# A change to a kernel

A Trainium2 kernel in raw Bass. Each change is traced through the code before it is run; then its result is given, and at the end why.

## The inputs

The reference program's inputs, by name, type and shape:

~~~text
x: float32 [8, 2048, 128]
adj: float32 [8, 2048, 2048]
L0_gnn_W: float32 [128, 128]
L0_gnn_b: float32 [128]
L1_gnn_WQ: float32 [128, 128]
L1_gnn_WK: float32 [128, 128]
L1_gnn_p: float32 [128]
L2_gnn_weight: float32 [128, 128]
L2_gnn_bias: float32 [128]
L3_gnn_W: float32 [128, 128]
L3_gnn_b: float32 [128]
~~~

## The kernel

This version passes the check below. Parts that the changes do not touch are left out, as marked.

~~~python
import concourse.bass as bass
from concourse import mybir
from contextlib import ExitStack
import numpy as np
F32 = mybir.dt.float32
F16 = mybir.dt.float16
BF16 = mybir.dt.bfloat16
I32 = mybir.dt.int32
ALU = mybir.AluOpType
ACT = mybir.ActivationFunctionType
AX = mybir.AxisListType
P = 128
BANK = 512
QUAD = 32
EPS = 1e-5
NEG_INF = -1e22
# ... lines 17 to 22 stand in the diff
    B, N, D = x.shape
    T = N // P
    CHUNKS = N // BANK
    PER = BANK // P
    STEPS = T // PER
    GROUPS = QUAD
    assert D == P and T % 2 == 0
    N_ACT = 12
    KIND = ["D"] * GROUPS
    for a in range(N_ACT):
        KIND[(a * GROUPS + GROUPS - 2) // N_ACT] = "A"
    N_OF = {k: KIND.count(k) for k in "AD"}
    RANK = [KIND[:g].count(KIND[g]) for g in range(GROUPS)]
    assert N_OF["A"] == N_ACT
    RING = 2
    assert N_OF["A"] % RING == 0 and N_OF["D"] % RING == 0
    TURN_ADJ = 2 * T
    TURN_PROJ = STEPS // 2
    TURN_ATT = 2 * T
    TURN_PER = TURN_ADJ + TURN_PROJ * 4 + TURN_ATT
    ACC_HALF = STEPS // 2
    ACC_PER = [8 * ACC_HALF + T, 8 * ACC_HALF]
    adj_turned = nc.dram_tensor("adj_turned", (B * T, P, N), F32, kind="Internal").ap()
    with ExitStack() as ctx:
        def sb(name, shape, dt=F32):
            return ctx.enter_context(nc.sbuf_tensor(name, shape, dt))
        def sem(name):
            return ctx.enter_context(nc.semaphore(name))
        big = sb("big", [P, T, N])
        ring = {"D": big[:, 0:4 * RING, :], "A": big[:, 4 * RING:8 * RING, :]}
        assert 8 * RING <= T
        xin = sb("xin", [P, T, D])
        xatt = sb("xatt", [P, T, D])
        supp = sb("supp", [P, T, D])
        q_f32 = sb("q_f32", [P, N])
        q_pair = sb("q_pair", [P, N])
# ... lines 59 to 64 stand in the diff
        x_turned = sb("x_turned", [P, 2, BANK])
        agg = sb("agg", [P, PER, D])
        pre = sb("pre", [P, PER, D])
        ident = sb("ident", [P, P])
        w_raw = sb("w_raw", [P, P])
        w_sb = {n: sb("w_" + n, [P, P]) for n in ("l0", "q", "k", "l2", "l3")}
        bias = {n: sb("bias_" + n, [P, P]) for n in ("l0", "l2", "l3")}
        p_col = sb("p_col", [P, 1])
        p_abs = sb("p_abs", [P, 1])
        p_sign = sb("p_sign", [P, 1])
        sign_window = sb("sign_window", [P, 2 * QUAD - 1])
        unit_window = sb("unit_window", [P, 2 * QUAD - 1], BF16)
        minus_half = sb("minus_half", [P, T])
# ... lines 78 to 84 stand in the diff
        deg_sum = sb("deg_sum", [P, 3, T])
        dis = sb("dis", [P, 3, T])
        stats = sb("stats", [P, PER, 6])
# ... lines 88 to 99 stand in the diff
        row_sum = sb("row_sum", [P, 1])
        row_inv = sb("row_inv", [P, 1])
        att_pre = sb("att_pre", [P, D])
        att_stats = sb("att_stats", [P, 6])
        att_mom = sb("att_mom", [P, 2])
        att_var = sb("att_var", [P, 1])
        att_rstd = sb("att_rstd", [P, 1])
        score = ctx.enter_context(nc.psum_tensor("score", [P, CHUNKS, BANK], F32))
        turn = [ctx.enter_context(nc.psum_tensor(f"turn{i}", [P, BANK], F32)) for i in range(2)]
        acc = [ctx.enter_context(nc.psum_tensor(f"acc{i}", [P, BANK], F32)) for i in range(2)]
        w0_loaded = sem("w0_loaded")
        weights_loaded = sem("weights_loaded")
        wait_carried = sem("wait_carried")
        ident_cleared = sem("ident_cleared")
        ident_ready = sem("ident_ready")
# ... lines 115 to 128 stand in the diff
        acc_free = [sem(f"acc{k}_free") for k in range(2)]
        tile_stored = sem("tile_stored")
        tiles_back = [sem(f"tiles_back{s}") for s in range(STEPS)]
        degree_step = sem("degree_step")
        degrees_ready = sem("degrees_ready")
        roots_ready = sem("roots_ready")
        residual_biased = sem("residual_biased")
        pre_ready = sem("pre_ready")
        stats_ready = sem("stats_ready")
        moments_ready = sem("moments_ready")
        variance_ready = sem("variance_ready")
# ... lines 140 to 147 stand in the diff
        rows_ready = {"D": sem("vector_rows_ready"), "A": sem("scalar_rows_ready")}
        rows_used = {"D": sem("vector_rows_used"), "A": sem("scalar_rows_used")}
        scores_read = sem("scores_read")
        mask_loaded = sem("mask_loaded")
        mask_ready = sem("mask_ready")
        bank_scored = sem("bank_scored")
        row_max_ready = sem("row_max_ready")
        neg_max_ready = sem("neg_max_ready")
        exp_ready = sem("exp_ready")
        row_inv_ready = sem("row_inv_ready")
        att_stats_ready = sem("att_stats_ready")
# ... lines 159 to 161 left out
        att_output = sem("att_output")
        block = ctx.enter_context(nc.Block())
        AHEAD = 1
        GRAPH = 3
        LI = {"layer0": 0, "layer2": 1, "layer3": 2}
        def turn_use(b, stage, i=0):
            at = {"adj": 0, "proj0": TURN_ADJ, "qk": TURN_ADJ + TURN_PROJ,
                  "att": TURN_ADJ + 2 * TURN_PROJ, "proj2": TURN_ADJ + 2 * TURN_PROJ + TURN_ATT,
                  "proj3": TURN_ADJ + 3 * TURN_PROJ + TURN_ATT}[stage]
            return b * TURN_PER + i + at
        def acc_use(b, stage, k, i=0):
            h, a = ACC_HALF, T if k == 0 else 0
            at = {"proj0": 0, "layer0": h, "qk": 2 * h, "att": 4 * h, "proj2": 4 * h + a,
                  "layer2": 5 * h + a, "proj3": 6 * h + a, "layer3": 7 * h + a}[stage]
            return b * ACC_PER[k] + i + at
        def scored(blocks):
            return blocks * N_OF[KIND[-1]] + RING
        def step_of(b, stage, s):
            return b * (GRAPH * STEPS) + (LI[stage] * STEPS + s)
        def settle(engine):
            engine.sem_inc(wait_carried, 1)
        TURN_AT = {4 + 4 * c: c for c in range(CHUNKS)}
# ... lines 184 to 189 stand in the diff
            block_of(b, 0, False)
            with engine.Fori(1, T) as t:
                block_of(b, t, True)
            tail(b)
        @block.sync
        def _(sp):
            sp.dma_start(w_raw[:], w0).then_inc(w0_loaded, 16)
            for n, v in (("q", wq), ("k", wk), ("l2", w2), ("l3", w3)):
                sp.dma_start(w_sb[n][:], v).then_inc(weights_loaded, 16)
            sp.dma_start(p_col[:], p.rearrange("(d a) -> d a", a=1)).then_inc(weights_loaded, 16)
            for n, v in (("l0", b0), ("l2", b2), ("l3", b3)):
                sp.dma_start(bias[n][:], v.rearrange("(a d) -> a d", a=1).broadcast_to([P, D])) \
# ... lines 202 to 207 stand in the diff
                with sp.Fori(0, T) as t:
                    sp.dma_start(xin[:, bass.ds(t, 1), :].rearrange("p a f -> p (a f)"), nodes[b * T + t]) \
                        .then_inc(xin_loaded, 16)
                sp.wait_ge(rows_used[KIND[-1]], scored(b * T))
                for i in range(RAW):
                    sp.dma_start(raw[i][:], rows[b * T + i]).then_inc(raw_loaded[i], 16)
            def store_tiles(b, h):
                for i in range(RAW):
                    for k in range(2):
                        sp.wait_ge(turn_free[k], turn_use(b, "adj", h * (2 * RAW) + (2 * i + 2)) + AHEAD)
                    settle(sp)
                    sp.dma_start(adj_turned[b * T + h * RAW + i], big[:, bass.ds(h * RAW + i, 1), :]) \
                        .then_inc(tile_stored, 16)
            def next_rows(b, h, i):
                sp.wait_ge(turn_full[1], turn_use(b, "adj", h * (2 * RAW) + (2 * (i - RAW) + 2)))
                settle(sp)
                sp.wait_ge(raw_abs_summed, b * T + h * RAW + (i - RAW + 1))
                sp.wait_ge(raw_summed, b * T + h * RAW + (i - RAW + 1))
                settle(sp)
                sp.dma_start(raw[i][:], rows[b * T + h * RAW + i]).then_inc(raw_loaded[i], 16)
            def store_output(b, s):
                sp.wait_ge(layer_output, step_of(b, "layer3", s) + 1)
                sp.dma_start(out[b, s * BANK:(s + 1) * BANK, :].rearrange("(t p) f -> p t f", p=P),
                             xatt[:, s * PER:(s + 1) * PER, :]).then_inc(out_stored, 16)
            def masks_and_tiles(b):
                with sp.Fori(0, T) as t:
                    sp.wait_ge(turn_full[1], turn_use(b, "att", t * 2))
                    sp.dma_start(att[:], rows[b * T + t]).then_inc(mask_loaded, 16)
                sp.wait_ge(tile_stored, b * (16 * T) + 16 * T)
                sp.wait_ge(rows_used[KIND[-1]], scored(b * T + T))
                settle(sp)
# ... lines 239 to 244 stand in the diff
                    next_rows(0, h, i)
                store_tiles(0, h - 1)
# ... lines 247 to 252 stand in the diff
                        next_rows(b + 1, h, i)
                    store_output(b, h - 1)
                    next_rows(b + 1, h, RAW - 1)
                    store_tiles(b + 1, h - 1)
                store_output(b, STEPS - 1)
                store_tiles(b + 1, T // RAW - 1)
            masks_and_tiles(B - 1)
            for s in range(STEPS):
                store_output(B - 1, s)
            sp.wait_ge(out_stored, B * STEPS * 16 + AHEAD)
        @block.gpsimd
        def _(pool):
            pool.memset(ident[:], 0.0).then_inc(ident_cleared, 1)
            pool.wait_ge(ident_cleared, 1)
# ... lines 267 to 272 stand in the diff
                    pool.wait_ge(turn_full[k], turn_use(b, proj, TURN_PROJ))
                for s in range(STEPS):
                    for j in range(PER):
                        t = s * PER + j
                        ins = pool.tensor_tensor(xs[:, t, :], xs[:, t, :], bias[name][:], ALU.add)
                    ins.then_inc(residual_biased, 1)
                for s in range(STEPS):
                    w = step_of(b, stage, s) + 1
                    pool.wait_ge(moments_ready, w)
                    settle(pool)
# ... lines 283 to 292 stand in the diff
                pool.tensor_scalar(att_var[:], att_mom[:, 1:2], EPS, None, ALU.add).then_inc(att_variance_ready, 1)
# ... lines 294 to 308 stand in the diff
            if k == 0:
                return nc.vector.tensor_copy(dst, turn[0][:])
            return nc.scalar.activation(dst, turn[1][:], ACT.Copy)
        def turn_tiles(eng, k, b, h, i):
            for j, c in enumerate((k, k + 2)):
                eng.wait_ge(turn_full[k], turn_use(b, "adj", h * (2 * RAW) + (2 * i + j + 1)))
                copy_turn(k, big[:, bass.ds(h * RAW + i, 1), c * BANK:(c + 1) * BANK].rearrange("p a n -> p (a n)")) \
                    .then_inc(turn_free[k], 1)
        def scale_support(k, b, li, s):
            for j in range(PER):
                t = s * PER + j
                dst, src, by = supp[:, t, :], acc[k][:, j * P:(j + 1) * P], dis[:, li, t:t + 1]
                if k == 0:
                    ins = nc.vector.tensor_scalar(dst, src, by, None, ALU.mult)
                else:
                    ins = nc.scalar.activation(dst, src, ACT.Copy, scale=by)
            ins.then_inc(acc_free[k], 1)
        def project(eng, k, b, proj, li, free_waits):
            for j in range(STEPS // 2):
                eng.wait_ge(turn_full[k], turn_use(b, proj, j + 1))
                copy_turn(k, x_turned[:, k, :]).then_inc(turn_free[k], 1)
                if j == 0:
                    free_waits()
                eng.wait_ge(acc_full[k], acc_use(b, proj, k, j + 1))
                scale_support(k, b, li, 2 * j + k)
        @block.scalar
        def _(act):
            act.wait_ge(weights_loaded, 16 * 8)
# ... lines 337 to 344 stand in the diff
            def exponentials(n):
                act.wait_ge(neg_max_ready, n)
                nc.scalar.activation(att[:], att[:], ACT.Exp, bias=neg_max[:], accum_out=row_sum[:]).then_inc(exp_ready, 1)
            def copy_weights(b, t, c):
                k = c % 2
                act.wait_ge(turn_full[k], turn_use(b, "att", t * 2 + (c // 2 + 1)))
                nc.scalar.activation(att_turned[:, k, :], turn[k][:], ACT.Copy).then_inc(turn_free[k], 1)
            def att_block(b, t, before):
                n = b * T + t
                for g in range(GROUPS):
                    if before and g == EXP_AT:
# ... lines 356 to 358 left out
                    if KIND[g] == "A":
                        act.wait_ge(rows_used["A"], n * N_OF["A"] + (RANK[g] + 1))
                        for u in range(P // QUAD):
                            ins = nc.scalar.activation(ring["A"][:, RANK[g] % RING * 4 + u, :], q_f32[:], ACT.Relu,
                                                       bias=k_f32[:, bass.ds(t * P + (QUAD * u + g), 1)])
                        ins.then_inc(rows_ready["A"], 1)
            def att_tail(b):
                exponentials(b * T + T)
                for c in (1, 3):
                    copy_weights(b, T - 1, c)
            def turn_block(b, h, i):
                act.wait_ge(raw_loaded[i], b * (16 * T // RAW) + h * 16 + 16)
# ... lines 371 to 376 stand in the diff
                for g in range(STEPS):
                    if g < 2:
                        act.wait_ge(turn_full[1], turn_use(b, "qk", g + 1))
# ... lines 380 to 393 stand in the diff
                project(act, 1, b, "proj3", 2, lambda: act.wait_ge(layer_output, step_of(b, "layer3", 0)))
                if more:
                    for t in range(T):
                        turn_block(b + 1, t // RAW, t % RAW)
                act.wait_ge(acc_full[1], acc_use(b, "layer3", 1, ACC_HALF))
            with act.Fori(0, T // RAW) as h:
                for i in range(RAW):
                    turn_block(0, h, i)
            with act.Fori(0, B - 1) as b:
                batch(b, True)
            batch(B - 1, False)
        @block.vector
# ... lines 406 to 415 stand in the diff
                    dve.wait_ge(acc_free[1], acc_use(b, stage, 1) + AHEAD)
                k = s % 2
                w = step_of(b, stage, s) + 1
                left = acc_use(b, stage, k, s // 2 + 1)
                dve.wait_ge(acc_full[k], left)
                src = acc[k][:].rearrange("p (j f) -> p j f", j=PER)
                if stage != "layer3":
                    nc.vector.tensor_tensor(agg[:], src, supp[:, s * PER:(s + 1) * PER, :], ALU.add) \
                        .then_inc(acc_free[k], 1)
                    dve.wait_ge(acc_free[k], left + AHEAD)
                    src = agg
                dve.wait_ge(residual_biased, w)
                for j in range(PER):
                    t = s * PER + j
                    ins = nc.vector.scalar_tensor_tensor(out=pre[:, j, :], in0=src[:, j, :],
                                                         scalar=dis[:, li, t:t + 1], in1=xs[:, t, :],
                                                         op0=ALU.mult, op1=ALU.add)
                if stage == "layer3":
                    ins.then_inc(acc_free[k], 1)
                    dve.wait_ge(acc_free[k], left + AHEAD)
                else:
                    ins.then_inc(pre_ready, 1)
                    dve.wait_ge(pre_ready, b * (2 * STEPS) + (li * STEPS + s + 1))
                for j in range(PER):
                    ins = nc.vector.bn_stats(stats[:, j, :], pre[:, j, :])
                ins.then_inc(stats_ready, 1)
                dve.wait_ge(stats_ready, w)
                settle(dve)
                for j in range(PER):
                    ins = nc.vector.bn_aggr(moments[:, j, :], stats[:, j, :])
                ins.then_inc(moments_ready, 1)
                dve.wait_ge(rstd_ready, w)
                for j in range(PER):
                    ins = nc.vector.tensor_scalar(xs[:, s * PER + j, :], pre[:, j, :], moments[:, j, 0:1],
                                                  rstd[:, j:j + 1], ALU.subtract, ALU.mult)
                ins.then_inc(layer_output, 1)
                dve.wait_ge(layer_output, w)
# ... lines 453 to 458 stand in the diff
                    if c < CHUNKS - 1:
                        dve.wait_ge(bank_scored, n * (CHUNKS - 1) + (c + 2 - CHUNKS))
                    else:
                        dve.wait_ge(rows_used[KIND[-1]], scored(n))
                    settle(dve)
                    part = att[:, c * BANK:(c + 1) * BANK]
                    nc.vector.tensor_tensor_reduce(out=part, in0=score[:, c, :], in1=part,
                                                   scale=1.0, scalar=-3.0e38, op0=ALU.add, op1=ALU.max,
                                                   accum_out=bank_max[:, c:c + 1]).then_inc(scores_read, 1)
                dve.wait_ge(scores_read, n * CHUNKS + CHUNKS)
                nc.vector.tensor_reduce(row_max[:], bank_max[:], AX.X, ALU.max).then_inc(row_max_ready, 1)
                dve.wait_ge(row_max_ready, n)
                nc.vector.tensor_scalar(neg_max[:], row_max[:], -1.0, None, ALU.mult).then_inc(neg_max_ready, 1)
            def copy_weights(b, t, c):
                dve.wait_ge(turn_full[0], turn_use(b, "att", t * 2 + (c // 2 + 1)))
                copy_turn(0, att_turned[:, 0, :]).then_inc(turn_free[0], 1)
            def norm_inputs(b, t):
                n = b * T + t + 1
                dve.wait_ge(exp_ready, n)
                nc.vector.reciprocal(row_inv[:], row_sum[:]).then_inc(row_inv_ready, 1)
                dve.wait_ge(row_inv_ready, n)
                dve.wait_ge(att_output, b * T + t + AHEAD)
                dve.wait_ge(acc_full[0], acc_use(b, "att", 0, t + 1))
                nc.vector.scalar_tensor_tensor(out=att_pre[:], in0=acc[0][:, 0:D], scalar=row_inv[:],
                                               in1=xin[:, bass.ds(t, 1), :].rearrange("p a f -> p (a f)"),
                                               op0=ALU.mult, op1=ALU.add).then_inc(acc_free[0], 1)
                dve.wait_ge(acc_free[0], acc_use(b, "att", 0, t + 1) + AHEAD)
                nc.vector.bn_stats(att_stats[:], att_pre[:]).then_inc(att_stats_ready, 1)
                dve.wait_ge(att_stats_ready, n)
                settle(dve)
                nc.vector.bn_aggr(att_mom[:], att_stats[:]).then_inc(att_moments_ready, 1)
            def att_out(b, t):
                dve.wait_ge(att_rstd_ready, b * T + t + 1)
                nc.vector.tensor_scalar(xatt[:, bass.ds(t, 1), :].rearrange("p a f -> p (a f)"), att_pre[:],
                                        att_mom[:, 0:1], att_rstd[:], ALU.subtract, ALU.mult).then_inc(att_output, 1)
            def att_block(b, t, before):
                n = b * T + t
                for g in range(GROUPS):
                    if before and g == NORM_AT:
# ... lines 498 to 503 stand in the diff
                            if before and (g, u) == MASKED_AT:
                                masked_scores(n)
                            ins = nc.vector.tensor_scalar(ring["D"][:, RANK[g] % RING * 4 + u, :], q_pair[:],
                                                          k_pair[:, bass.ds(t * P + (QUAD * u + g), 1)], None, ALU.max)
                        ins.then_inc(rows_ready["D"], 1)
            def att_tail(b):
                masked_scores(b * T + T)
                for c in (0, 2):
                    copy_weights(b, T - 1, c)
                norm_inputs(b, T - 1)
                att_out(b, T - 1)
# ... lines 515 to 530 stand in the diff
                dve.wait_ge(degree_step, b * 3 + 1)
                nc.vector.scalar_tensor_tensor(out=diag_fix[:, 0, :], in0=diag[:], scalar=-1.0, in1=diag[:],
                                               op0=ALU.mult, op1=ALU.max)
                nc.vector.scalar_tensor_tensor(out=diag_fix[:, 1, :], in0=diag_one[:], scalar=-1.0, in1=diag_one[:],
                                               op0=ALU.mult, op1=ALU.max).then_inc(degree_step, 1)
                dve.wait_ge(degree_step, b * 3 + 2)
                nc.vector.tensor_tensor(diag_more[:], diag_fix[:, 1, :], diag_fix[:, 0, :], ALU.subtract) \
                    .then_inc(degree_step, 1)
# ... lines 539 to 544 stand in the diff
                graph_layer(b, "layer0", xin)
                for g in range(STEPS):
                    if g < 2:
# ... lines 548 to 587 stand in the diff
                project(dve, 0, b, "proj2", 1, lambda: None)
                graph_layer(b, "layer2", xatt)
                project(dve, 0, b, "proj3", 2, lambda: None)
                for s in range(STEPS):
                    if more:
                        for t in turned_beside(s):
                            turn_block(b + 1, t // RAW, t % RAW)
                        if s == STEPS - 1:
                            turn_block(b + 1, T // RAW - 1, RAW - 1)
                            degrees(b + 1)
                    layer_step(b, "layer3", xatt, s)
            with dve.Fori(0, T // RAW) as h:
                for i in range(RAW):
                    turn_block(0, h, i)
            degrees(0)
            with dve.Fori(0, B - 1) as b:
                batch(b, True)
            batch(B - 1, False)
        @block.tensor
        def _(pe):
            for k in range(2):
                pe.sem_inc(turn_free[k], AHEAD)
                pe.sem_inc(acc_free[k], AHEAD)
# ... lines 611 to 624 stand in the diff
                    ins = nc.tensor.transpose(turn[k][:, j * P:(j + 1) * P], src(j), ident[:])
                ins.then_inc(turn_full[k], 1)
            def project(b, stage, xs, arrived, multiply):
                def turn_step(g):
                    arrived(g)
                    turn_four(b, stage, g % 2, g // 2, lambda j: xs[:, g * PER + j, :])
                turn_step(0)
                for g in range(STEPS):
                    if g + 1 < STEPS:
                        turn_step(g + 1)
                    pe.wait_ge(turn_free[g % 2], turn_use(b, stage, g // 2 + 1) + AHEAD)
                    multiply(g)
            def support(b, stage, name):
                def multiply(g):
                    k = g % 2
                    pe.wait_ge(acc_free[k], acc_use(b, stage, k, g // 2) + AHEAD)
                    for j in range(PER):
                        ins = nc.tensor.matmul(acc[k][:, j * P:(j + 1) * P], x_turned[:, k, j * P:(j + 1) * P],
                                               w_sb[name][:], start=True, stop=True)
                    ins.then_inc(acc_full[k], 1)
                return multiply
            def turn_chunk(b, h, i, c):
                if c == 0:
                    pe.wait_ge(raw_loaded[i], b * (16 * T // RAW) + h * 16 + 16)
                turn_four(b, "adj", c % 2, h * (2 * RAW) + (2 * i + c // 2),
                          lambda j: raw[i][:, (c * PER + j) * P:(c * PER + j + 1) * P])
            def graph_layer(b, stage, arrived, beside=None):
                for k in range(2):
                    pe.wait_ge(acc_free[k], acc_use(b, stage, k) + AHEAD)
                for s in range(STEPS):
                    k = s % 2
                    pe.wait_ge(acc_free[k], acc_use(b, stage, k, s // 2) + AHEAD)
                    arrived(s)
                    for j in range(PER):
                        t = s * PER + j
                        for m in range(T):
                            ins = nc.tensor.matmul(acc[k][:, j * P:(j + 1) * P], big[:, t, m * P:(m + 1) * P],
                                                   supp[:, m, :], start=(m == 0), stop=(m == T - 1))
                            if j == PER - 1 and m == T - 1:
                                ins.then_inc(acc_full[k], 1)
                            if beside is not None:
                                beside(s, j * T + m)
            def turn_beside(b, s, n):
# ... lines 668 to 672 left out
                if t in turned_beside(s):
                    turn_chunk(b, t // RAW, t % RAW, c)
            def queries_keys(b):
                def multiply(g):
                    for k, name in enumerate(("q", "k")):
                        pe.wait_ge(acc_free[k], acc_use(b, "qk", k, g) + AHEAD)
                        nc.tensor.matmul(acc[k][:], w_sb[name][:], x_turned[:, g % 2, :], start=True, stop=True) \
                            .then_inc(acc_full[k], 1)
                return multiply
            def turn_weights(b, t, c):
                turn_four(b, "att", c % 2, t * 2 + c // 2, lambda j: att[:, (c * PER + j) * P:(c * PER + j + 1) * P])
            def weigh(b, t, c):
                k = c % 2
                pe.wait_ge(turn_free[k], turn_use(b, "att", t * 2 + (c // 2 + 1)) + AHEAD)
                if c == 0:
                    pe.wait_ge(acc_free[0], acc_use(b, "att", 0, t) + AHEAD)
                for j in range(PER):
                    ins = nc.tensor.matmul(acc[0][:, 0:D], att_turned[:, k, j * P:(j + 1) * P], xin[:, c * PER + j, :],
                                           start=(c == 0 and j == 0), stop=(c == CHUNKS - 1 and j == PER - 1))
                if c == CHUNKS - 1:
                    ins.then_inc(acc_full[0], 1)
            def att_block(b, t, before):
                n = b * T + t
                for g in range(GROUPS):
# ... lines 697 to 704 left out
                    window = unit_window if kind == "D" else sign_window
                    for c in range(CHUNKS):
                        if g == 0:
                            pe.wait_ge(scores_read, n * CHUNKS + (c + 1))
                        for part in range(2 if kind == "D" else 1):
                            for u in range(P // QUAD):
                                row = ring[kind][:, RANK[g] % RING * 4 + u, :]
                                row = halves(row)[:, c * BANK:(c + 1) * BANK, part] if kind == "D" else \
                                    row[:, c * BANK:(c + 1) * BANK]
                                ins = nc.tensor.matmul(score[QUAD * u:QUAD * (u + 1), c, :],
                                                       window[:, QUAD - 1 - g:2 * QUAD - 1 - g], row,
                                                       start=(g == 0 and part == 0), stop=(g == GROUPS - 1 and (kind == "A" or part == 1)),
                                                       tile_position=(0, QUAD * u))
                        if g == GROUPS - 1 and c < CHUNKS - 1:
                            ins.then_inc(bank_scored, 1)
                    ins.then_inc(rows_used[kind], 1)
# ... lines 721 to 727 left out
            def batch(b, more):
# ... lines 729 to 731 left out
                project(b, "qk", xin, lambda g: pe.wait_ge(layer_output, step_of(b, "layer0", g) + 1), queries_keys(b))
                attention(pe, b, att_block, att_tail)
                project(b, "proj2", xatt, lambda g: pe.wait_ge(att_output, b * T + (g + 1) * PER + AHEAD),
# ... lines 735 to 738 left out
                if more:
                    graph_layer(b, "layer3", lambda t: None, lambda s, n: turn_beside(b + 1, s, n))
                    for c in range(CHUNKS):
                        turn_chunk(b + 1, T // RAW - 1, RAW - 1, c)
                else:
                    graph_layer(b, "layer3", lambda t: None)
            with pe.Fori(0, T // RAW) as h:
                for i in range(RAW):
                    for c in range(CHUNKS):
                        turn_chunk(0, h, i, c)
            with pe.Fori(0, B - 1) as b:
                batch(b, True)
            batch(B - 1, False)
_INS = ["x", "adj", "L0_gnn_W", "L0_gnn_b", "L1_gnn_WQ", "L1_gnn_WK", "L1_gnn_p", "L2_gnn_weight", "L2_gnn_bias",
        "L3_gnn_W", "L3_gnn_b"]
_OUTS = [((8, 2048, 128), "float32")]
def kernel(**inputs):
# ... lines 756 to 765 left out
    for i, (shape, dtype) in enumerate(_OUTS):
# ... lines 767 to 772 left out
~~~

## The check

Each version is built for the chip and then run in the instruction-level simulator with its race detector on. The run must end, and the outputs must be finite and agree with the reference within bounds. A version can fail by a data race, a semaphore race, a deadlock, NaN or inf, wrong values, a read of memory that it has not written, or a refusal by the build. The simulator fills memory that was never written with NaN and refuses most reads of bytes that still belong to an earlier tile.

## Change 1, to the kernel above

~~~diff
--- before.py
+++ after.py
@@ -17,6 +17,7 @@
 FLOAT_EXPONENT = 0x7F800000
 HIGH_11_BITS = -(1 << 13)
 UP = 8192.0
+NORM_BOUND = 1.01 * P
 def halves(words):
     return words[:, :].bitcast(F16).rearrange("p (n e) -> p n e", e=2)
 def build(nc, x, adj, w0, b0, wq, wk, p, w2, b2, w3, b3, out):
@@ -59,6 +60,7 @@
         k_f32 = sb("k_f32", [P, N])
         k_pair = supp[:, :, :].rearrange("p t d -> p (t d)")
         att = sb("att", [P, N])
+        q_high, k_high = big[:, 1, :], big[:, 3, :]
         raw = [q_f32, q_pair, k_f32, att]
         RAW = len(raw)
         att_turned = sb("att_turned", [P, 2, BANK])
@@ -78,7 +80,6 @@
         deg = sb("deg", [P, T])
         deg_abs = sb("deg_abs", [P, T])
         diag = sb("diag", [P, T])
-        diag_prod = sb("diag_prod", [P, P])
         diag_one = sb("diag_one", [P, T])
         diag_fix = sb("diag_fix", [P, 2, T])
         diag_more = sb("diag_more", [P, T])
@@ -88,12 +89,15 @@
         moments = sb("moments", [P, PER, 2])
         var_eps = sb("var_eps", [P, PER])
         rstd = sb("rstd", [P, PER])
-        peak = sb("peak", [P, 2])
-        peak1 = sb("peak1", [P, 1])
-        peak2 = sb("peak2", [P, 1])
+        plus_half = sb("plus_half", [P, 1])
+        ones = sb("ones", [P, 2])
+        norm2 = sb("norm2", [P, 2])
+        bound2 = sb("bound2", [P, 1])
+        bound = sb("bound", [P, 1])
+        bound_p = sb("bound_p", [P, 1])
         unit = sb("unit", [P, 1])
         unit_inv = sb("unit_inv", [P, 1])
-        scale_up = sb("scale_up", [P, 2])
+        scale_up = sb("scale_up", [P, 1])
         bank_max = sb("bank_max", [P, CHUNKS])
         row_max = sb("row_max", [P, 1])
         neg_max = sb("neg_max", [P, 1])
@@ -115,14 +119,18 @@
         windows_cleared = sem("windows_cleared")
         minus_half_ready = sem("minus_half_ready")
         p_split = sem("p_split")
-        sign_window_ready = sem("sign_window_ready")
+        unit_step = sem("unit_step")
+        squares_ready = sem("squares_ready")
+        norms_ready = sem("norms_ready")
+        bound_ready = sem("bound_ready")
+        scale_ready = sem("scale_ready")
         w0_turned = sem("w0_turned")
         w0_ready = sem("w0_ready")
         xin_loaded = sem("xin_loaded")
         raw_loaded = [sem(f"raw{i}_loaded") for i in range(RAW)]
         raw_abs_summed = sem("raw_abs_summed")
         raw_summed = sem("raw_summed")
-        diag_summed = sem("diag_summed")
+        diag_loaded = sem("diag_loaded")
         turn_full = [sem(f"turn{k}_full") for k in range(2)]
         turn_free = [sem(f"turn{k}_free") for k in range(2)]
         acc_full = [sem(f"acc{k}_full") for k in range(2)]
@@ -140,8 +148,6 @@
         rstd_ready = sem("rstd_ready")
         layer_output = sem("layer_output")
         out_stored = sem("out_stored")
-        peak_step = sem("peak_step")
-        scaled_up = sem("scaled_up")
         high_ready = sem("high_ready")
         low_written = sem("low_written")
         high_written = sem("high_written")
@@ -184,6 +190,7 @@
         COPY_AT = {8 + 4 * c: c for c in range(CHUNKS)}
         MULTIPLY_AT = {10 + 4 * c: c for c in range(CHUNKS)}
         MASKED_AT, EXP_AT, NORM_AT, OUTPUT_AT = (1, 2), 5, 26, 30
+        MASK_AT = 24
         def turned_beside(s):
             return range(max(0, s * PER - 1), s * PER + PER - 1)
         def attention(engine, b, block_of, tail):
@@ -202,6 +209,11 @@
                     .then_inc(weights_loaded, 16)
             rows = adj.rearrange("b (t p) m -> (b t) p m", p=P)
             nodes = x.rearrange("b (t p) f -> (b t) p f", p=P)
+            diagonals = adj.rearrange("b n m -> b (n m)")[:, 0:N * N:N + 1].rearrange("b (t p) -> b p t", p=P)
+            def load_diagonal(b):
+                sp.wait_ge(degrees_ready, b + AHEAD)
+                settle(sp)
+                sp.dma_start(diag[:], diagonals[b], allow_slow_non_contiguous=True).then_inc(diag_loaded, 16)
             def first_loads(b):
                 sp.wait_ge(att_output, b * T + AHEAD)
                 settle(sp)
@@ -239,6 +251,7 @@
                 for s in range(STEPS):
                     with sp.Fori(s * PER, (s + 1) * PER) as t:
                         sp.dma_start(big[:, bass.ds(t, 1), :], adj_turned[b * T + t]).then_inc(tiles_back[s], 16)
+            load_diagonal(0)
             first_loads(0)
             with sp.Fori(1, T // RAW) as h:
                 for i in range(RAW):
@@ -247,6 +260,7 @@
             store_tiles(0, T // RAW - 1)
             with sp.Fori(0, B - 1) as b:
                 masks_and_tiles(b)
+                load_diagonal(b + 1)
                 first_loads(b + 1)
                 for h in range(1, T // RAW):
                     for i in range(RAW - 1):
@@ -267,6 +281,8 @@
             pool.affine_select(out=ident[:], in_=ident[:], compare_op=ALU.not_equal, fill=1.0, base=0,
                                pattern=[[-1, P]], channel_multiplier=1).then_inc(ident_ready, 1)
             pool.wait_ge(minus_half_ready, 1)
+            pool.wait_ge(bound_ready, 2)
+            pool.tensor_tensor(bound[:], bound2[:], plus_half[:], ALU.pow).then_inc(bound_ready, 1)
             pool.wait_ge(weights_loaded, 16 * 8)
             def graph_layer(b, stage, proj, xs, name):
                 for k in range(2):
@@ -283,10 +299,6 @@
                     pool.tensor_scalar(var_eps[:], moments[:, :, 1], EPS, None, ALU.add).then_inc(variance_ready, 1)
                     pool.wait_ge(variance_ready, w)
                     pool.tensor_tensor(rstd[:], var_eps[:], minus_half[:, 0:PER], ALU.pow).then_inc(rstd_ready, 1)
-            def mask(n):
-                pool.wait_ge(mask_loaded, n * 16 + 16)
-                settle(pool)
-                pool.tensor_scalar(att[:], att[:], 0.0, NEG_INF, ALU.is_le, ALU.mult).then_inc(mask_ready, 1)
             def att_root(n):
                 pool.wait_ge(att_moments_ready, n)
                 settle(pool)
@@ -294,15 +306,12 @@
                 pool.wait_ge(att_variance_ready, n)
                 pool.tensor_tensor(att_rstd[:], att_var[:], minus_half[:, 0:1], ALU.pow).then_inc(att_rstd_ready, 1)
             with pool.Fori(0, B) as b:
-                pool.wait_ge(degrees_ready, b + 1)
+                pool.wait_ge(degrees_ready, b + 1 + AHEAD)
                 for i in range(GRAPH):
                     pool.tensor_tensor(dis[:, i, :], deg_sum[:, i, :], minus_half[:], ALU.pow).then_inc(roots_ready, 1)
                 graph_layer(b, "layer0", "proj0", xin, "l0")
-                mask(b * T)
-                with pool.Fori(1, T) as t:
-                    mask(b * T + t)
+                with pool.Fori(1, T + 1) as t:
                     att_root(b * T + t)
-                att_root(b * T + T)
                 graph_layer(b, "layer2", "proj2", xatt, "l2")
                 graph_layer(b, "layer3", "proj3", xatt, "l3")
         def copy_turn(k, dst):
@@ -337,8 +346,6 @@
             act.wait_ge(windows_cleared, 2)
             nc.scalar.activation(p_abs[:], p_col[:], ACT.Abs).then_inc(p_split, 1)
             nc.scalar.activation(p_sign[:], p_col[:], ACT.Sign).then_inc(p_split, 1)
-            act.wait_ge(p_split, 2)
-            nc.scalar.activation(sign_window[:, QUAD - 1:QUAD], p_sign[:], ACT.Copy).then_inc(sign_window_ready, 1)
             act.wait_ge(w0_turned, 1)
             nc.scalar.activation(w_sb["l0"][:], score[:, 0, 0:P], ACT.Copy).then_inc(w0_ready, 1)
             act.wait_ge(w0_ready, 1)
@@ -371,6 +378,12 @@
                 nc.scalar.activation(score[:].rearrange("p c n -> p (c n)"), raw[i][:], ACT.Abs,
                                      accum_out=deg_abs[:, bass.ds(h * RAW + i, 1)]).then_inc(raw_abs_summed, 1)
                 turn_tiles(act, 1, b, h, i)
+            def high_halves(b, g):
+                cols = slice(g * BANK, (g + 1) * BANK)
+                act.wait_ge(high_ready, b * STEPS + (g + 1))
+                nc.scalar.activation(halves(q_pair)[:, cols, 1], q_high[:, cols], ACT.Copy)
+                nc.scalar.activation(halves(k_pair)[:, cols, 1], k_high[:, cols], ACT.Copy, scale=-1.0) \
+                    .then_inc(high_written, 1)
             def batch(b, more):
                 act.wait_ge(roots_ready, b * GRAPH + 1)
                 project(act, 1, b, "proj0", 0, lambda: None)
@@ -380,14 +393,13 @@
                         copy_turn(1, x_turned[:, 1, :]).then_inc(turn_free[1], 1)
                     act.wait_ge(acc_full[1], acc_use(b, "qk", 1, g + 1))
                     nc.scalar.activation(k_f32[:, g * BANK:(g + 1) * BANK], acc[1][:], ACT.Copy,
-                                         scale=p_abs[:]).then_inc(acc_free[1], 1)
-                act.wait_ge(high_ready, b + 1)
-                for i, dst in enumerate((q_pair, k_pair)):
-                    ins = nc.scalar.activation(halves(dst)[:, :, 1], big[:, 2 * i + 1, :], ACT.Copy)
-                ins.then_inc(high_written, 1)
+                                         scale=scale_up[:]).then_inc(acc_free[1], 1)
+                    if g > 0:
+                        high_halves(b, g - 1)
+                high_halves(b, STEPS - 1)
                 act.wait_ge(tile_stored, b * (16 * T) + 16 * T)
                 act.wait_ge(acc_free[1], acc_use(b, "qk", 1, STEPS) + AHEAD)
-                act.wait_ge(low_written, b + 1)
+                act.wait_ge(low_written, b * STEPS + STEPS)
                 attention(act, b, att_block, att_tail)
                 act.wait_ge(roots_ready, b * GRAPH + GRAPH)
                 project(act, 1, b, "proj2", 1, lambda: act.wait_ge(rows_used[KIND[-1]], scored(b * T + T)))
@@ -406,10 +418,36 @@
         def _(dve):
             nc.vector.memset(sign_window[:], 0.0).then_inc(windows_cleared, 1)
             nc.vector.memset(unit_window[:], 0.0).then_inc(windows_cleared, 1)
+            nc.vector.memset(plus_half[:], 0.5)
+            nc.vector.memset(ones[:], 1.0)
             nc.vector.memset(minus_half[:], -0.5).then_inc(minus_half_ready, 1)
             dve.wait_ge(windows_cleared, 2)
             dve.wait_ge(p_split, 2)
             dve.wait_ge(ident_ready, 1)
+            dve.wait_ge(weights_loaded, 16 * 8)
+            dve.wait_ge(minus_half_ready, 1)
+            for i, name in enumerate(("q", "k")):
+                nc.vector.tensor_tensor(pre[:, i, :], w_sb[name][:], w_sb[name][:], ALU.mult) \
+                    .then_inc(squares_ready, 1)
+            dve.wait_ge(norms_ready, 1)
+            for i in range(2):
+                ins = nc.vector.tensor_scalar(norm2[:, i:i + 1], score[:, i, 0:1], NORM_BOUND, None, ALU.mult)
+            ins.then_inc(bound_ready, 1)
+            dve.wait_ge(bound_ready, 1)
+            nc.vector.tensor_tensor(bound2[:], norm2[:, 0:1], norm2[:, 1:2], ALU.max).then_inc(bound_ready, 1)
+            dve.wait_ge(bound_ready, 3)
+            nc.vector.tensor_scalar(bound_p[:], bound[:], p_abs[:], 1e-30, ALU.mult, ALU.max).then_inc(unit_step, 1)
+            dve.wait_ge(unit_step, 1)
+            nc.vector.tensor_scalar(unit[:].bitcast(I32), bound_p[:].bitcast(I32), FLOAT_EXPONENT, None,
+                                    ALU.bitwise_and).then_inc(unit_step, 1)
+            dve.wait_ge(unit_step, 2)
+            for window in (unit_window, sign_window):
+                nc.vector.tensor_scalar(window[:, QUAD - 1:QUAD], unit[:], p_sign[:], 1.0 / UP, ALU.mult, ALU.mult)
+            nc.vector.reciprocal(unit_inv[:], unit[:]).then_inc(unit_step, 1)
+            dve.wait_ge(unit_step, 3)
+            nc.vector.tensor_scalar(scale_up[:], unit_inv[:], p_abs[:], UP, ALU.mult, ALU.mult) \
+                .then_inc(scale_ready, 1)
+            dve.wait_ge(scale_ready, 1)
             def layer_step(b, stage, xs, s):
                 li = LI[stage]
                 if s == 0:
@@ -453,6 +491,10 @@
             def graph_layer(b, stage, xs):
                 for s in range(STEPS):
                     layer_step(b, stage, xs, s)
+            def mask(n):
+                dve.wait_ge(mask_loaded, n * 16 + 16)
+                settle(dve)
+                nc.vector.tensor_scalar(att[:], att[:], 0.0, NEG_INF, ALU.is_le, ALU.mult).then_inc(mask_ready, 1)
             def masked_scores(n):
                 dve.wait_ge(mask_ready, n)
                 for c in range(CHUNKS):
@@ -498,6 +540,8 @@
                         norm_inputs(b, t - 1)
                     if before and g == OUTPUT_AT:
                         att_out(b, t - 1)
+                    if g == MASK_AT:
+                        mask(n)
                     if KIND[g] == "D":
                         dve.wait_ge(rows_used["D"], n * N_OF["D"] + (RANK[g] + 1))
                         for u in range(P // QUAD):
@@ -515,16 +559,13 @@
             def turn_block(b, h, i):
                 t = h * RAW + i
                 dve.wait_ge(raw_loaded[i], b * (16 * T // RAW) + h * 16 + 16)
-                nc.vector.tensor_reduce(deg[:, bass.ds(t, 1)], raw[i][:], AX.X, ALU.add)
-                nc.vector.tensor_tensor(diag_prod[:], raw[i][:, bass.ds(t * P, P)], ident[:], ALU.mult) \
-                    .then_inc(raw_summed, 1)
+                nc.vector.tensor_reduce(deg[:, bass.ds(t, 1)], raw[i][:], AX.X, ALU.add).then_inc(raw_summed, 1)
                 turn_tiles(dve, 0, b, h, i)
-                dve.wait_ge(raw_summed, b * T + h * RAW + (i + 1))
-                nc.vector.tensor_reduce(diag[:, bass.ds(t, 1)], diag_prod[:], AX.X, ALU.add).then_inc(diag_summed, 1)
-                dve.wait_ge(diag_summed, b * T + h * RAW + (i + 1))
             def degrees(b):
-                dve.wait_ge(diag_summed, b * T + T)
+                dve.wait_ge(raw_summed, b * T + T)
+                dve.wait_ge(diag_loaded, b * 16 + 16)
                 dve.wait_ge(raw_abs_summed, b * T + T)
+                settle(dve)
                 nc.vector.tensor_scalar(deg_sum[:, 0, :], deg[:], 1.0, None, ALU.add)
                 nc.vector.tensor_scalar(deg_sum[:, 2, :], deg[:], 1e-8, None, ALU.add)
                 nc.vector.tensor_scalar(diag_one[:], diag[:], 1.0, None, ALU.add).then_inc(degree_step, 1)
@@ -539,6 +580,17 @@
                 dve.wait_ge(degree_step, b * 3 + 3)
                 nc.vector.tensor_tensor(deg_sum[:, 1, :], deg_abs[:], diag_more[:], ALU.add) \
                     .then_inc(degrees_ready, 1)
+            def split(b, g):
+                cols = slice(g * BANK, (g + 1) * BANK)
+                for k, src, high in ((0, q_f32, q_high), (1, k_f32, k_high)):
+                    dve.wait_ge(acc_free[k], acc_use(b, "qk", k, g + 1) + AHEAD)
+                    ins = nc.vector.tensor_scalar(high[:, cols].bitcast(I32), src[:, cols].bitcast(I32),
+                                                  HIGH_11_BITS, None, ALU.bitwise_and)
+                ins.then_inc(high_ready, 1)
+                dve.wait_ge(high_ready, b * STEPS + (g + 1))
+                nc.vector.tensor_tensor(halves(q_pair)[:, cols, 0], q_f32[:, cols], q_high[:, cols], ALU.subtract)
+                nc.vector.tensor_tensor(halves(k_pair)[:, cols, 0], k_high[:, cols], k_f32[:, cols], ALU.subtract) \
+                    .then_inc(low_written, 1)
             def batch(b, more):
                 dve.wait_ge(roots_ready, b * GRAPH + 1)
                 project(dve, 0, b, "proj0", 0, lambda: None)
@@ -548,40 +600,15 @@
                         dve.wait_ge(turn_full[0], turn_use(b, "qk", g + 1))
                         copy_turn(0, x_turned[:, 0, :]).then_inc(turn_free[0], 1)
                     dve.wait_ge(acc_full[0], acc_use(b, "qk", 0, g + 1))
-                    nc.vector.tensor_scalar(q_f32[:, g * BANK:(g + 1) * BANK], acc[0][:], p_abs[:], None, ALU.mult) \
+                    nc.vector.tensor_scalar(q_f32[:, g * BANK:(g + 1) * BANK], acc[0][:], scale_up[:], None, ALU.mult) \
                         .then_inc(acc_free[0], 1)
-                for k in range(2):
-                    dve.wait_ge(acc_free[k], acc_use(b, "qk", k, STEPS) + AHEAD)
-                nc.vector.tensor_reduce(peak[:, 0:1], q_f32[:], AX.X, ALU.max, apply_absolute_value=True)
-                nc.vector.tensor_reduce(peak[:, 1:2], k_f32[:], AX.X, ALU.max, apply_absolute_value=True) \
-                    .then_inc(peak_step, 1)
-                dve.wait_ge(peak_step, b * 5 + 1)
-                nc.vector.scalar_tensor_tensor(out=peak1[:], in0=peak[:, 0:1], scalar=1e-30, in1=peak[:, 1:2],
-                                               op0=ALU.max, op1=ALU.max).then_inc(peak_step, 1)
-                dve.wait_ge(peak_step, b * 5 + 2)
-                nc.vector.tensor_scalar(unit[:].bitcast(I32), peak1[:].bitcast(I32), FLOAT_EXPONENT, None,
-                                        ALU.bitwise_and).then_inc(peak_step, 1)
-                dve.wait_ge(peak_step, b * 5 + 3)
-                nc.vector.tensor_scalar(unit_window[:, QUAD - 1:QUAD], unit[:], p_sign[:], 1.0 / UP, ALU.mult, ALU.mult)
-                nc.vector.reciprocal(unit_inv[:], unit[:]).then_inc(peak_step, 1)
-                dve.wait_ge(peak_step, b * 5 + 4)
-                nc.vector.tensor_scalar(scale_up[:, 0:1], unit_inv[:], UP, None, ALU.mult)
-                nc.vector.tensor_scalar(scale_up[:, 1:2], unit_inv[:], -UP, None, ALU.mult).then_inc(peak_step, 1)
-                dve.wait_ge(peak_step, b * 5 + 5)
-                dve.wait_ge(tile_stored, b * (16 * T) + 16 * T)
-                nc.vector.tensor_scalar(big[:, 0, :], q_f32[:], scale_up[:, 0:1], None, ALU.mult)
-                nc.vector.tensor_scalar(big[:, 2, :], k_f32[:], scale_up[:, 1:2], None, ALU.mult).then_inc(scaled_up, 1)
-                dve.wait_ge(scaled_up, b + 1)
-                for i in range(2):
-                    ins = nc.vector.tensor_scalar(big[:, 2 * i + 1, :].bitcast(I32), big[:, 2 * i, :].bitcast(I32),
-                                                  HIGH_11_BITS, None, ALU.bitwise_and)
-                ins.then_inc(high_ready, 1)
-                dve.wait_ge(high_ready, b + 1)
-                for i, dst in enumerate((q_pair, k_pair)):
-                    ins = nc.vector.tensor_tensor(halves(dst)[:, :, 0], big[:, 2 * i, :], big[:, 2 * i + 1, :], ALU.subtract)
-                ins.then_inc(low_written, 1)
-                dve.wait_ge(low_written, b + 1)
-                dve.wait_ge(high_written, b + 1)
+                    if g == 0:
+                        dve.wait_ge(tile_stored, b * (16 * T) + 16 * T)
+                    else:
+                        split(b, g - 1)
+                split(b, STEPS - 1)
+                dve.wait_ge(low_written, b * STEPS + STEPS)
+                dve.wait_ge(high_written, b * STEPS + STEPS)
                 dve.wait_ge(out_stored, b * (16 * STEPS) + AHEAD)
                 attention(dve, b, att_block, att_tail)
                 dve.wait_ge(roots_ready, b * GRAPH + GRAPH)
@@ -611,14 +638,19 @@
             for kind in "AD":
                 pe.sem_inc(rows_used[kind], RING)
             pe.sem_inc(scores_read, CHUNKS)
-            for ahead in (att_output, out_stored):
+            for ahead in (att_output, out_stored, degrees_ready):
                 pe.sem_inc(ahead, AHEAD)
             pe.wait_ge(ident_ready, 1)
             pe.wait_ge(w0_loaded, 16)
             nc.tensor.transpose(score[:, 0, 0:P], w_raw[:], ident[:]).then_inc(w0_turned, 1)
             pe.wait_ge(w0_ready, 1)
             pe.wait_ge(weights_loaded, 16 * 8)
-            pe.wait_ge(sign_window_ready, 1)
+            pe.wait_ge(squares_ready, 2)
+            pe.wait_ge(minus_half_ready, 1)
+            for i in range(2):
+                ins = nc.tensor.matmul(score[:, i, 0:2], pre[:, i, :], ones[:], start=True, stop=True)
+            ins.then_inc(norms_ready, 1)
+            pe.wait_ge(scale_ready, 1)
             def turn_four(b, stage, k, i, src):
                 pe.wait_ge(turn_free[k], turn_use(b, stage, i) + AHEAD)
                 for j in range(PER):
~~~

### Trace

1. The hunks in order.
- Constants: `NORM_BOUND = 1.01 * P`.
- Buffers: `q_high`, `k_high` alias `big[:, 1, :]` and `big[:, 3, :]`. `diag_prod` and the peak buffers go. `plus_half`, `ones`, `norm2`, `bound2`, `bound`, `bound_p` arrive, and `scale_up` becomes [P, 1].
- Semaphores: `unit_step`, `squares_ready`, `norms_ready`, `bound_ready`, `scale_ready`, `diag_loaded` arrive. `sign_window_ready`, `diag_summed`, `peak_step`, `scaled_up` go.
- `MASK_AT = 24`.
- SP: `load_diagonal(b)` by a strided DMA into `diag`.
- Pool: a `pow` for `bound`; the mask leaves Pool; `degrees_ready` is offset by AHEAD.
- ACT: the sign window write goes; `high_halves` runs per bank.
- DVE: set-up chain, `mask`, `turn_block` without the diagonal, `split` per bank.
- PE: `degrees_ready` pre-increment, two norm matmuls into `score`.

2. Set-up cycle. DVE waits `windows_cleared` 2 (its own memsets), `p_split` 2 (ACT), `ident_ready`, `weights_loaded` 128, `minus_half_ready`. ACT gives `p_split`, then waits `w0_turned`, which PE gives after `ident_ready` and `w0_loaded`. PE then waits `w0_ready`, `squares_ready` 2, and `minus_half_ready`. DVE's squares need none of PE's later steps. PE gives `norms_ready`; DVE gives `bound_ready` 1 and 2; Pool's `pow` gives 3; DVE goes on to `scale_ready`; PE goes on. Pool waits `ident_ready`-side work, `minus_half_ready` and `bound_ready` 2 before anything PE needs. No cycle.

3. Are the set-up operands written before they are read? `ones` and `plus_half` are memset on DVE just before `minus_half`, whose increment is the last of the three. DVE completes in queue order, so `minus_half_ready` 1 covers both for PE and Pool. `pre[:, i, :]` has free size D = 128 at i = 0, 1, within PER = 4. `squares_ready` 2 covers both for PE.

4. The norm matmul: lhsT `pre[:, i, :]` [128, 128], rhs `ones` [128, 2], output `score[:, i, 0:2]`, banks 0 and 1. Does bank 0 collide with the transpose of w0 or ACT's read? PE waits `w0_ready` first, which follows ACT's read. DVE reads `score[:, i, 0:1]` after `norms_ready`. The first attention or ACT write to `score` by `turn_block` comes from ACT with `ACT.Abs` into all of `score`.
That ACT write waits `raw_loaded[i]`, and printed lines show no wait on `norms_ready`. `turn_block(0, 0, 0)` on ACT follows `w0_ready` at once: act waits `w0_ready` 1, then definitions, then `turn_block`. `raw_loaded[0]` is given by SP in `first_loads(0)`.

5. Can that load come before PE's norm matmul? SP runs `load_diagonal(0)`, then `first_loads(0)`: `wait_ge(att_output, 0 + AHEAD)`, given by PE's `sem_inc(att_output, AHEAD)`; xin DMAs; `rows_used[KIND[-1]] >= scored(0)` = RING, also given by PE's set-up `sem_inc`. Then `raw[i]` loads. All of these `sem_inc` lines stand before `pe.wait_ge(ident_ready, 1)`. So `raw_loaded[0]` can reach 16 with no dependence on DVE's squares or on the norm matmul.
ACT's write to `score` [P, CHUNKS * BANK] = 4 banks then has as predecessors: `weights_loaded`, `windows_cleared`, its own `p_split`, `w0_turned`, `w0_ready`, and `raw_loaded[0]`. PE's matmuls into banks 0 and 1 have `w0_ready`, `squares_ready`, `minus_half_ready`. Neither side names the other.

6. Does a hidden ordering exist? The raw load is ordered after PE's `sem_inc`s, which precede the matmul, so that gives nothing. The turn wait: `turn_block` on ACT issues the `ACT.Abs` activation before `turn_tiles`, whose first wait is `turn_full[1]`; so the activation is not held by PE's transposes, which come after `scale_ready`. The printed ACT set-up shows `act.wait_ge(w0_ready, 1)` followed by definitions and `with act.Fori(0, T // RAW) as h`. The gap between the printed `exponentials` and the set-up is filled by the hunk's region; its printed context ends at `act.wait_ge(w0_ready, 1)`. Could `load_diagonal(0)` hold SP? It waits `degrees_ready >= 0 + AHEAD` = 1, which PE's pre-increment supplies, also before the matmul. It does not hold.

7. What did the earlier code have at this place? PE waited `w0_ready`, and the only earlier use of `score` was the transpose, read by ACT itself; ACT's own queue and `w0_ready` then ordered the first `ACT.Abs`. The two matmuls and DVE's reads of `score[:, i, 0:1]` are new users of banks 0 and 1 that this order does not cover. The Trainium skill says that two engines on one bank and quadrant at once raise a collision and must be guarded by semaphore. DVE's norm read is likewise unordered with ACT's write: if the activation lands between, the norm read is |adj| data and the unit is wrong. That follows to a failure.

8. The diagonal. The source is `adj` flattened with step N + 1, count N, rearranged to p, t: [128, 16] with single elements, 2048 runs, within the 65,535 limit. The slice `0:N*N:N+1` gives 2048 elements, since 2047 * 2049 = N*N - 1. In batch b + 1, `load_diagonal` waits `degrees_ready >= b + 2`, the last step of `degrees(b)`, after all reads of `diag` and, through the chain of `degree_step`, complete. `degrees(b)` waits `diag_loaded` 16(b+1). Pool's wait `b + 1 + AHEAD` matches.

9. `split`: does `q_high` (`big` tile 1) meet a pending `tile_stored` or layer0 read? g = 0 waits `tile_stored` before `split(b, 0)`; layer0's matmuls precede qk through `layer_output`. The low half of `k_pair` aliases `supp`, whose last layer0 reads precede. `raw` `q_pair` is free once turned. `high_halves(g)` waits `high_ready` g + 1; `k_high - k_f32` with scale -1 on the high half sums to -k, consistent with max(q, -k). `scale_up` is UP * p_abs / unit for both, and ACT's k scaling waits by way of PE's `scale_ready`.

10. `mask` at g = 24 of block t: SP loads `att` after `turn_full[1]` reaches 2t uses; DVE increments `mask_ready` n + 1; `masked_scores(n)` waits n in the next block. Pool's att_root loop covers 1 to T. Exp and turn of block t - 1 come at g of 5 to 20, before 24. Closed.

11. Forecast: the surest fault is the start. PE's two norm matmuls and DVE's reads of `score` banks 0 and 1 have no semaphore order with ACT's first `ACT.Abs` write over all four banks. A race detector needs only the missing order, so it would be met in set-up, before any wrong value reaches an output.

Verdict before the run: it fails with a data race (chance of passing: 17 in 100).

### Result

The version failed with a data race.

~~~text
PsumBankConflict: PSUM bank conflict (core 0): Activation WRITE(score) and the earlier PE WRITE(score) both use PSUM bank 0, partitions 0-31, and nothing orders them: the earlier instruction is PE instruction #2 and engine Activation is only synchronized with PE instructions through #1.
Prior Instruction I-5610 :  PE Matmult wait:S[minus_half_ready]>=1 out=[dt.float32@score_set:[[2048, 128], [1, 2]]] in=[dt.float32@ones_set:[[2, 128], [1, 2]], dt.float32@pre_set:[[512, 128], [1, 128]]] start_tensor_calc=True stop_tensor_calc=True tile_size=(128, 128) tile_position=(0, 0) 
Current Instruction I-1067 : ACT Activation out=[dt.float32@score_set:[[2048, 128], [1, 2048]], dt.float32@deg_abs_set:R[Activation_tmp_1065][[16, 128], [1, 1]]] in=[dt.float32@q_f32_set:[[2048, 128], [1, 2048]], 0, 1, 0] func=ActivationFunctionType.Abs  update:S[raw_abs_summed]++1
~~~

## Trying a fix

Steps 5 to 7 found this fault. I-5610, PE instruction #2, is the first norm matmul, writing `score` bank 0; I-1067 is the `ACT.Abs` write of `turn_block`. Activation knows PE only through #1, the transpose. ACT must wait `scale_ready`, which also follows DVE's norm reads.

~~~diff
--- before.py
+++ after.py
@@ -350,4 +350,5 @@
             nc.scalar.activation(w_sb["l0"][:], score[:, 0, 0:P], ACT.Copy).then_inc(w0_ready, 1)
             act.wait_ge(w0_ready, 1)
+            act.wait_ge(scale_ready, 1)
             def exponentials(n):
                 act.wait_ge(neg_max_ready, n)
~~~

`scale_ready` follows `norms_ready` and both DVE reads of `score`, so neither new user of banks 0 and 1 is left unordered against ACT's first write. It also covers ACT's read of `scale_up`. ACT has already given `p_split` and `w0_ready`, so the set-up chain needs nothing behind the new wait and cannot deadlock on it. The remaining risk is a hidden fault in the diagonal load, the moved mask or the banked split, whose counts recount cleanly. Chance of passing: 77 in 100.

The patched version passed the check.

The run confirms that ordering ACT's first Abs after `scale_ready` suffices; it was not on a chip. The patch cures the fault and keeps the change. "ACT must wait `scale_ready`" is too strong: `bound_ready` at 1 already follows both norm reads. The chosen wait also holds the Abs behind Pool's `pow` and the scale chain, so it gives up that set-up overlap. `turn_block` needs no other edit.

## Why change 1 failed

The rule comes from the PSUM page of the Trainium skill: two engines on one bank and quadrant must be guarded by semaphore. Before the change, the transpose was PE's only set-up write to `score`, and `w0_turned` covered it.

An overlap on a chip raises an error and can spoil data, and an Abs that lands between the product and DVE's read would corrupt the norm (not run); how often timing keeps them apart is unknown.

The trace in hindsight. The forecast of a data race was right. Steps 5 and 6 decided it.

Step 2 is false in "before anything PE needs": Pool gives `ident_ready`, for which PE waits, ahead of its `minus_half_ready` and `bound_ready` waits; the finding of no cycle stands.

Step 10 is false in "at g of 5 to 20": `EXP_AT` is 5, but `TURN_AT` starts at 4 and gives 4, 8, 12, 16; all still lie before 24.

The patched version settles, for this checker, the diagonal load, the split and the moved mask. Step 7's DVE read of `score` stays there, now ordered before ACT's write.

To carry over. When set-up code borrows a PSUM bank, list the first later access, read or write, to the same bank and quadrants on every other engine and find the semaphore, or chain of semaphores, that orders it after the borrowed use; an earlier handshake on the same tensor covers only what preceded it.
